# A change to a kernel

A Trainium2 kernel in raw Bass. Each change is traced through the code before it is run; then its result is given, and at the end why.

## The inputs

From the reference program:

~~~python
kernel_name = 'mk_xattn_ffn_d2_seqx_r4_8d9725'
~~~

The reference program's inputs, by name, type and shape:

~~~text
x: float32 [8, 512, 256]
ctx_1024: float32 [8, 512, 256]
mask_Bx1xSxS2_if1: int32 [8, 1, 512, 512]
L0_xattn_W_Q: float32 [16, 256, 64]
L0_xattn_W_K: float32 [16, 256, 64]
L0_xattn_W_V: float32 [16, 256, 64]
L0_xattn_W_O: float32 [16, 64, 256]
L0_xattn_b_Q: float32 [16, 64]
L0_xattn_b_K: float32 [16, 64]
L0_xattn_b_V: float32 [16, 64]
L0_xattn_b_O: float32 [256]
L0_ffn_rhs: float32 [256, 256]
L1_xattn_w_q: float32 [256, 256]
L1_xattn_w_k: float32 [256, 256]
L1_xattn_w_v: float32 [256, 256]
L1_xattn_w_o: float32 [256, 256]
L1_ffn_g1: float32 [256]
L1_ffn_g2: float32 [256]
L1_ffn_wq: float32 [256, 256]
L1_ffn_wk: float32 [256, 64]
L1_ffn_wv: float32 [256, 64]
L1_ffn_wo: float32 [256, 256]
L1_ffn_gate: float32 [256, 4]
L1_ffn_w1: float32 [4, 256, 768]
L1_ffn_w2: float32 [4, 768, 256]
L1_ffn_w3: float32 [4, 256, 768]
~~~

## The kernel

This version passes the check below. Parts that the changes do not touch are left out, as marked.

~~~python
from contextlib import ExitStack
import concourse.bass as bass
from concourse import mybir
F32 = mybir.dt.float32
F32R = mybir.dt.float32r
BF16 = mybir.dt.bfloat16
FP8 = mybir.dt.float8e4
U16 = mybir.dt.uint16
I32 = mybir.dt.int32
U32 = mybir.dt.uint32
ACT = mybir.ActivationFunctionType
ALU = mybir.AluOpType
AX = mybir.AxisListType.X
P = 128
B, S, D = 8, 512, 256
TT = S // P
# ... lines 17 to 23 left out
ROWS_AT = {3: 0, 2: 512, 0: 1024, 1: 1280}
ROW_SETS = ((0, 1), (2,), (3,))
COLS_AT = {0: 0, 1: 512, 3: 896, 2: 1024}
class Steps:
    def __init__(self, engine, sem, per_batch=0, batch=None, passed=None, offset=0):
        self.engine, self.sem, self.per, self.batch = engine, sem, per_batch, batch
# ... lines 30 to 33 left out
    def wait(self):
        base = 0 if self.batch is None else self.batch * self.per
        self.engine.wait_ge(self.sem, base + self.n)
        if self.batch is not None:
            self.engine.sem_inc(self.passed, 1)
    def end(self):
        assert self.batch is None or self.n == self.last, (self.n, self.last)
# ... lines 41 to 122 left out
def phase_l0_attention(nc, X, consts, wts_ld, x, ctx, W_Q, W_K, W_V, W_O, b_Q, b_K, b_V, b_O):
    ident, identb, identr, mask_qk = (consts[n] for n in ("ident", "identb", "identr", "mask_qk"))
    SLOTS = 4
    N, NPAIR = B * H, H // 2
# ... lines 127 to 129 left out
    with ExitStack() as stack:
# ... lines 131 to 133 left out
        ps = stack.enter_context(nc.psum_tensor("l0_ps", [P, 4096], F32))
        ROWS, TURNED, MISC, OUT = 0, 1536, 3072, 3584
        PROBS_AT = (0, 128, 384, 768)
# ... lines 137 to 154 left out
        zT = sb("zT", [P, NPAIR, S])
# ... lines 156 to 213 left out
        def _(sp):
# ... lines 215 to 231 left out
            def spread(to, rows, pair, src, signal):
                for m in (2 * pair, 2 * pair + 1):
                    sp.dma_start(to[rows, m % SLOTS, :].bitcast(F32), src[half_of(m), pair % 2, :].bitcast(F32)
                                 ).then_inc(signal[pair % 2], 16)
            load_ctx(1)
            for n, i, h in steps(-LEAD):
                pair = queries_in(n)
                if pair is not None:
# ... lines 240 to 242 left out
                    spread(Q1, slice(0, DH0), pair, Q_hi, q_put)
                    sp.wait_ge(q_lo, pair + 1)
                    spread(Q1, slice(DH0, P), pair, Q_lo, q_put)
                pair = keys_in(n)
                if pair is not None:
                    sp.wait_ge(k_hi, pair + 1)
                    spread(K1, slice(0, DH0), pair, K_hi, k_put)
                    spread(K1, slice(DH0, P), pair, K_hi, k_put)
# ... lines 251 to 257 left out
        def _(pool):
# ... lines 259 to 273 left out
            def add_bias(i, t):
                pool.wait_ge(xn_ready, i + 1)
                xt = rows_of(X, i, t)
                pool.tensor_tensor(xt, xt, bo[:, :], ALU.add).then_inc(bias_added, 1)
# ... lines 278 to 298 left out
        def _(dve):
# ... lines 300 to 375 left out
            def take_turned(n):
# ... lines 377 to 379 left out
                dve.tensor_copy(probs[:, n % SLOTS, 1024:CAUSAL], ps[:, TURNED + 1024:TURNED + CAUSAL]).then_inc(taken_2, 1)
# ... lines 381 to 408 left out
            def add_out(i, quad, half):
# ... lines 410 to 414 left out
                dve.tensor_tensor(xb, xb, ps[:, OUT:OUT + 512], ALU.add).then_inc(x_done, 1)
            dve.wait_ge(tables_ready, 3)
            for n, i, h in steps(-LEAD):
# ... lines 418 to 421 left out
                if queries_in(n) is not None:
# ... lines 423 to 428 left out
                if keys_in(n) is not None:
# ... lines 430 to 436 left out
        def _(act):
            def copy_x(i):
# ... lines 439 to 441 left out
                at = MISC if i == 0 else OUT
                act.activation(xnT[:, i % 2, :, :].rearrange("p c n -> p (c n)"), ps[:, at:at + S].bitcast(BF16),
                               ACT.Copy).then_inc(xnT_ready, 1)
            def copy_ctx(i):
# ... lines 446 to 449 left out
                act.activation(ctxT[:, i % 2, :, :].rearrange("p c n -> p (c n)"), ps[:, OUT:OUT + S].bitcast(BF16),
                               ACT.Copy).then_inc(ctxT_ready, 1)
            def take_v(i, u):
# ... lines 453 to 455 left out
                at = TURNED + 512 * (u % 2) if i == 0 else OUT
                act.activation(V[:, i % 2, u // 2, u % 2 * 512:(u % 2 + 1) * 512], ps[:, at:at + 512], ACT.Copy
                               ).then_inc(v_taken, 1)
            def exponent(n):
                if n >= 2:
                    act.wait_ge(turned_2, n - 1)
                for k, blocks in enumerate(SETS):
                    act.wait_ge(max_ready, ALL_SETS * n + k + 1)
                    for qt in blocks:
                        at, to, w = ROWS + ROWS_AT[qt], PROBS_AT[qt], (qt + 1) * P
                        act.activation(row_probs[:, n % 2, to:to + w], ps[:, at:at + w], ACT.Exp,
# ... lines 467 to 482 left out
            def take_turned(n):
# ... lines 484 to 486 left out
                act.activation(probs[:, n % SLOTS, 0:1024], ps[:, TURNED:TURNED + 1024], ACT.Copy
                               ).then_inc(taken_013, 1)
            def take_z(p):
# ... lines 490 to 492 left out
                act.activation(zT[:, p % NPAIR, :], ps[:, OUT:OUT + S], ACT.Identity,
# ... lines 494 to 509 left out
            for n, i, h in steps(-LEAD):
                if keys_in(n) is not None:
# ... lines 512 to 514 left out
                if queries_in(n) is not None:
# ... lines 516 to 518 left out
                if pair_of(n) is not None:
# ... lines 520 to 528 left out
        def _(pe):
            def turn_x(i):
                pe.wait_ge(xn_ready, i + 1)
                at = MISC if i == 0 else OUT
                transposed(pe, ps[:, at:at + S].bitcast(BF16), xnb, identb).then_inc(turned_x, 1)
            def turn_ctx(i):
                pe.wait_ge(ctxb_ready, i + 1)
                transposed(pe, ps[:, OUT:OUT + S].bitcast(BF16), ctxb, identb).then_inc(turned_ctx, 1)
            def project_v(i, u):
                t, half = u // 2, u % 2
                at = TURNED + 512 * (u % 2) if i == 0 else OUT
# ... lines 540 to 584 left out
            def turn_probs(n):
# ... lines 586 to 590 left out
                for kbs, signal in (((0, 1, 3), turned_013), ((2,), turned_2)):
                    for kb in kbs:
                        for qt in range(kb, TT):
                            to, at = TURNED + COLS_AT[kb] + (qt - kb) * P, PROBS_AT[qt] + kb * P
                            mm = pe.transpose(ps[:, to:to + P], row_probs[:, n % 2, at:at + P], ident[:, :])
                    mm.then_inc(signal, 1)
            def weigh_v(p):
# ... lines 598 to 602 left out
                for kb in range(TT):
                    for e in range(2):
                        m = 2 * p + e
                        mm = pe.matmul(ps[e * DH0:(e + 1) * DH0, OUT + kb * P:OUT + S],
# ... lines 607 to 610 left out
            def project_out(i, quad, half):
                pe.wait_ge(z_ready, NPAIR * i + QUAD * (quad + 1))
                for p in range(QUAD * quad, QUAD * (quad + 1)):
                    for t in (0, 1):
                        q0 = (2 * half + t) * P
                        mm = pe.matmul(ps[:, OUT + t * D:OUT + (t + 1) * D], zT[:, p, q0:q0 + P], wo[:, p, :],
# ... lines 617 to 630 left out
            for n, i, h in steps(-LEAD):
                if keys_in(n) is not None:
# ... lines 633 to 635 left out
                if queries_in(n) is not None:
                    project_q(queries_in(n))
                for place in (FIRST, SECOND):
                    if place == SECOND and is_head(n):
                        turn_probs(n)
                    if place == FIRST and pair_of(n) is not None:
# ... lines 642 to 667 left out
GROUPS = H1 // GROUP
# ... lines 669 to 673 left out
PAIRS = H1 // 2
NP, NG = B * PAIRS, B * GROUPS
STACK_LD = 12 * 16
PACKED = GROUPS // 2
class PairHeads:
    def __init__(self, nc, stack, sem, causal, kv_heads, parts, wo):
        self.nc, self.sem, self.causal, self.kv_heads = nc, sem, causal, kv_heads
        self.parts, self.wo = parts, wo
        def sb(name, shape, dt=F32):
            return stack.enter_context(nc.sbuf_tensor(sem.phase + "_" + name, shape, dt))
        self.ps = stack.enter_context(nc.psum_tensor(sem.phase + "_ps", [P, 4096], F32))
        self.TURNED, self.OUT = 6 * BANK, 7 * BANK
        self.row_w = [(qt + 1) * P if causal else S for qt in range(TT)]
        self.first_q = [kb * P if causal else 0 for kb in range(TT)]
        if causal:
            self.cols_of, self.rows_of = [(0,), (1, 3), (2,)], [(3,), (2,), (1, 0)]
            self.probs_at, self.width = [0, 512, 1024, 896], CAUSAL
            self.turn_at, self.project_at, self.take_at = 1, (0, 1), (0, 0)
            self.weigh_at = {(0, 2): (0,), (1, 0): (1,), (1, 2): (2, 3)}
        else:
            self.cols_of, self.rows_of = [(0,), (1,), (2,), (3,)], [(0,), (1,), (2,), (3,)]
            self.probs_at, self.width = [0, 512, 1024, 1536], TT * S
            self.turn_at, self.project_at, self.take_at = 2, (1, 3), (1, 1)
            self.weigh_at = {(0, 1): (0,), (0, 3): (1,), (1, 0): (2,), (1, 1): (3,)}
        self.STAGES = len(self.cols_of)
        self.STEPS = NP + PAIRS + 2 + causal
        self.kv_group = kv_heads // GROUPS
        self.kv_slots = PAIRS if kv_heads == H1 else kv_heads
        self.units = [("rows", n, s) for n in range(2) for s in range(self.STAGES)]
        for n in range(NP):
            for s in range(self.STAGES):
                self.units += [("cols", n, s)] + ([("rows", n + 2, s)] if n + 2 < NP else [])
        self.unit = {u: k for k, u in enumerate(self.units)}
        self.QS = sb("QS", [P, PAIRS, S], F32R)
        self.KS = sb("KS", [P, self.kv_slots, S], F32R)
        self.QF = sb("QF", [P, 2, S], F32R)
        self.maxes = sb("maxes", [P, 3, (TT - 1) * (HALF + 1) + P], F32R)
        self.probs = sb("probs", [P, 4, 2, self.width])
        self.V = sb("V", [P, GROUPS, TT, self.kv_group, 2 * DH1])
        self.z_raw, self.sums = sb("z_raw", [P, S]), sb("sums", [P, S])
        self.z_odd, self.zT = sb("z_odd", [P, S]), sb("zT", [P, 2, PACKED, S])
        self.queries_set, self.keys_set = sem("queries_set"), sem("keys_set")
        self.stack_ld = [sem(f"stack_ld_{g}") for g in range(GROUPS)]
        self.v_ld = [sem(f"v_ld_{g}") for g in range(GROUPS)]
        self.rows_psum, self.row_max = sem("rows_psum"), sem("row_max")
        self.max_psum, self.max_taken = sem("max_psum"), sem("max_taken")
        self.cols_psum, self.probs_ready = sem("cols_psum"), sem("probs_ready")
        self.weighed, self.z_taken, self.sums_spread = sem("weighed"), sem("z_taken"), sem("sums_spread")
        self.log_ready, self.recip_ready = sem("log_ready"), sem("recip_ready")
        self.odd_ready, self.z_ready = sem("odd_ready"), sem("z_ready")
        self.out_psum, self.x_added = sem("out_psum"), sem("x_added")
    def maxima_after(self, n, s):
        return TT * n + sum(len(qts) for qts in self.rows_of[:s + 1])
    def probs_after(self, n, s):
        return self.STAGES * n + s + 1
    def at(self, kind, n, s):
        return 2 * BANK * (self.unit[kind, n, s] % 3)
# ... lines 731 to 736 stand in the diff
        g = n // 2 - 1 if n % 2 == 0 else (n - 1) // 2 - 1
        return g if 0 <= g < NG else None
    def group_taken_in(self, n):
        parity, _ = self.take_at
        g = (n - 3 - (1 - parity)) // 2
        return g if n % 2 == parity and 0 <= g < NG else None
    def clear_rows(self, eng, tile, g, value, signal, done=None):
        per = tile.shape[1] // GROUPS
        for e in range(2):
            eng.memset(tile[e * HALF:e * HALF + DH1, per * g:per * (g + 1), :].bitcast(F32), value).then_inc(signal, 1)
            if done is not None:
                eng.wait_ge(signal, done + e + 1)
    def set_queries(self, dve):
        self.clear_rows(dve, self.QS, 0, 0.0, self.queries_set)
    def set_keys(self, pool):
        self.clear_rows(pool, self.KS, 0, 1.0, self.keys_set, 0)
        pool.memset(self.maxes[:, :, :].bitcast(F32), 0.0).then_inc(self.keys_set, 1)
        pool.wait_ge(self.keys_set, 3)
        for g in range(1, GROUPS):
            self.clear_rows(pool, self.KS, g, 1.0, self.keys_set, self.set_before(g - 1))
            self.clear_rows(pool, self.QS, g, 0.0, self.keys_set, self.set_before(g - 1) + 2)
    def set_before(self, g):
        return 3 + 4 * g
    def load_group(self, sp, i, g, kinds=("q", "k")):
        if i:
            sp.wait_ge(self.cols_psum, self.probs_after(PAIRS * (i - 1) + 2 * g + 1, self.STAGES - 1))
        for to, what, per, order in (
                (self.QS, "q", 2, (0, 0, 1)), (self.KS, "k", 2 if self.kv_slots == PAIRS else 1, (0, 1, 0))):
            if what not in kinds:
                continue
            for e in range(2):
                for r, part in enumerate(order):
                    dst = to[e * HALF + (r + 1) * DH1:e * HALF + (r + 2) * DH1, :, :].bitcast(F32)
                    if per == 2:
                        rows = self.parts[what][i, part, 4 * g * DH1:4 * (g + 1) * DH1, :]
                        sp.dma_start(dst[:, 2 * g:2 * g + 2, :],
                                     rows.rearrange("(h e d) n -> e d h n", e=2, d=DH1)[e]
                                     ).then_inc(self.stack_ld[g], 16)
                    else:
                        sp.dma_start(dst[:, g, :], self.parts[what][i, part, g * DH1:(g + 1) * DH1, :]
                                     ).then_inc(self.stack_ld[g], 16)
    def load_values(self, sp, i, g):
        if i:
            sp.wait_ge(self.weighed, TT * (GROUPS * (i - 1) + g + 1))
        sp.dma_start(self.V[:, g, :, :, :].rearrange("p t h e -> p (t h e)"), self.parts["v"][i, g]
                     ).then_inc(self.v_ld[g], 16)
    def pe_program(self, pe, identb, identr, neg_ident, halves=None, masks=None, masks_ld=None,
                   wo_ld=None):
        ps = self.ps
        def keys_of(n):
            return (n % PAIRS) * self.kv_slots // PAIRS
        def wait_for_unit(kind, n, s):
            k = self.unit[kind, n, s]
            if k >= 3:
                was, m, r = self.units[k - 3]
                if was == "rows":
                    pe.wait_ge(self.row_max, self.maxima_after(m, r))
                else:
                    pe.wait_ge(self.probs_ready, self.probs_after(m, r))
        def score_rows(n, s):
            i, p, qts = n // PAIRS, n % PAIRS, self.rows_of[s]
# ... lines 798 to 804 left out
            to = self.at("rows", n, s)
            for qt in qts:
                w, off = self.row_w[qt], 2 * P * (qt != qts[0])
                for e in range(2):
                    half = slice(e * HALF, (e + 1) * HALF)
                    mm = pe.matmul(ps[:, to + e * BANK + off:to + e * BANK + off + w],
                                   self.QS[half, p, qt * P:(qt + 1) * P], self.KS[half, keys_of(n), 0:w],
                                   start=(qt == qts[0]), stop=not (masks or halves))
            if halves:
                pick, cut = halves
                for part in range(2):
                    for e in range(2):
                        half, diagonal = slice(e * HALF, (e + 1) * HALF), to + e * BANK + self.row_w[qts[0]] - P
                        mm = pe.matmul(ps[:, diagonal:diagonal + len(qts) * P].rearrange("p (b m) -> p b m", m=P),
                                       pick[half, part, :],
                                       cut[half, part, :].unsqueeze(1).to_broadcast([HALF, len(qts), P]),
                                       start=False, stop=(part == 1))
            if masks:
                for e in range(2):
                    mm = pe.matmul(ps[:, to + e * BANK:to + e * BANK + S], identb[:, :],
                                   masks[0][:, i % 2, qts[0], :], start=False, stop=True)
            mm.then_inc(self.rows_psum, 1)
        def turn_max(n):
            pe.matmul(ps[:, self.TURNED:self.TURNED + S], neg_ident[:, :], self.QS[:, n % PAIRS, :],
                      start=True, stop=False)
            pe.wait_ge(self.row_max, TT * (n + 1))
            for qt in range(TT):
                at, rows = qt * (HALF + 1), HALF + 1 if qt < TT - 1 else P
                mm = pe.matmul(ps[0:rows, self.TURNED + qt * P:self.TURNED + (qt + 1) * P],
                               self.maxes[:, n % 3, at:at + rows], identr[:, :], start=False, stop=(qt == TT - 1))
            mm.then_inc(self.max_psum, 1)
        def score_cols(n, s):
            if s == 0:
                pe.wait_ge(self.max_taken, n + 1)
            wait_for_unit("cols", n, s)
            to, kbs = self.at("cols", n, s), self.cols_of[s]
            for kb in kbs:
                q0, off = self.first_q[kb], self.probs_at[kb] - self.probs_at[kbs[0]]
                for e in range(2):
                    half = slice(e * HALF, (e + 1) * HALF)
                    mm = pe.matmul(ps[:, to + e * BANK + off:to + e * BANK + off + S - q0],
                                   self.KS[half, keys_of(n), kb * P:(kb + 1) * P], self.QF[half, n % 2, q0:S],
                                   start=(kb == kbs[0]), stop=not (masks or halves))
            if halves:
                pick, cut = halves
                for part in range(2):
                    for e in range(2):
                        half = slice(e * HALF, (e + 1) * HALF)
                        blocks = ps[:, to + e * BANK:to + (e + 1) * BANK].rearrange("p (b m) -> p b m", m=P)
                        mm = pe.matmul(blocks[:, 0:3 * len(kbs) - 2:3, :], cut[half, part, :],
                                       pick[half, part, :].unsqueeze(1).to_broadcast([HALF, len(kbs), P]),
                                       start=False, stop=(part == 1))
            if masks:
                for e in range(2):
                    mm = pe.matmul(ps[:, to + e * BANK:to + e * BANK + S], identb[:, :],
                                   masks[1][:, n // PAIRS % 2, kbs[0], :], start=False, stop=True)
            mm.then_inc(self.cols_psum, 1)
        def weigh(g, kb, n):
            if kb == 0:
                pe.wait_ge(self.probs_ready, self.probs_after(2 * g + 1, self.STAGES - 1))
# ... lines 865 to 872 stand in the diff
                               self.V[:, g % GROUPS, kb, j % self.kv_group, :],
                               self.probs[:, (2 * g + j // 2) % 4, j % 2, to:to + S - q0],
                               start=(kb == 0), stop=(kb == TT - 1))
            mm.then_inc(self.weighed, 1)
        def project_out(n):
            i, t = self.projection_at(n)
# ... lines 879 to 889 stand in the diff
        pe.wait_ge(self.keys_set, 3)
        for n in range(2):
            for s in range(self.STAGES):
                score_rows(n, s)
            if n == 0:
                turn_max(0)
        for n in range(self.STEPS):
            g = self.group_weighed_in(n)
            for s in range(self.STAGES):
                if n < NP:
                    score_cols(n, s)
                if n + 2 < NP:
                    score_rows(n + 2, s)
                if s == self.turn_at and n + 1 < NP:
                    turn_max(n + 1)
                if g is not None:
                    for kb in self.weigh_at.get((n % 2, s), ()):
                        weigh(g, kb, n)
                if self.project_at == (n % 2, s) and self.projection_at(n):
                    project_out(n)
    def dve_program(self, dve, add):
        ps = self.ps
        def row_max(n, s):
            if s == 0 and n >= 3:
                dve.wait_ge(self.max_psum, n - 2)
            dve.wait_ge(self.rows_psum, self.STAGES * n + s + 1)
            to, qts = self.at("rows", n, s), self.rows_of[s]
            for qt in qts:
                off, slot = 2 * P * (qt != qts[0]), qt * (HALF + 1)
                dve.tensor_reduce(self.maxes[:, n % 3, slot:slot + HALF + 1:HALF],
                                  ps[:, to:to + 2 * BANK].rearrange("p (e m) -> p e m", e=2
                                                                    )[:, :, off:off + self.row_w[qt]],
                                  AX, ALU.max).then_inc(self.row_max, 1)
        def take(g):
            dve.wait_ge(self.weighed, TT * (g + 1))
            if g:
                dve.wait_ge(self.z_ready, g)
            dve.tensor_copy(self.z_raw[:, :], ps[:, self.OUT:self.OUT + S]).then_inc(self.z_taken, 1)
        def spread(g):
            dve.wait_ge(self.z_taken, g + 1)
            dve.stream_shuffle(self.sums[:, :], self.z_raw[:, :], [DH1 * (1 - g % 2)] * 32
                               ).then_inc(self.sums_spread, 1)
        dve.wait_ge(self.keys_set, 3)
        for n in range(2):
            for s in range(self.STAGES):
                row_max(n, s)
        for n in range(self.STEPS + 1):
            g = self.group_taken_in(n)
            for s in range(self.STAGES):
                if n + 2 < NP:
# ... lines 940 to 950 stand in the diff
        def take_max(n):
            act.wait_ge(self.max_psum, n + 1)
            act.activation(self.QF[:, n % 2, :], ps[:, self.TURNED:self.TURNED + S], ACT.Copy, scale=-1.0
                           ).then_inc(self.max_taken, 1)
        def exponent(n, s):
            act.wait_ge(self.cols_psum, self.probs_after(n, s))
            if s == 0 and n >= 4:
                act.wait_ge(self.weighed, TT * ((n - 4) // 2 + 1))
            at, kbs = self.at("cols", n, s), self.cols_of[s]
            to, w = self.probs_at[kbs[0]], sum(S - self.first_q[kb] for kb in kbs)
            act.activation(self.probs[:, n % 4, :, to:to + w],
                           ps[:, at:at + 2 * BANK].rearrange("p (e m) -> p e m", e=2)[:, :, 0:w], ACT.Exp,
                           scale=DH1 ** -0.5).then_inc(self.probs_ready, 1)
        def invert_sums(g):
            act.wait_ge(self.sums_spread, g + 1)
            act.activation(self.sums[:, :], self.sums[:, :], ACT.Ln).then_inc(self.log_ready, 1)
            act.wait_ge(self.log_ready, g + 1)
            act.activation(self.sums[:, :], self.sums[:, :], ACT.Exp, scale=-1.0, bias=keep[:, g % 2:g % 2 + 1]
                           ).then_inc(self.recip_ready, 1)
        take_max(0)
        for n in range(NP + 3):
            for s in range(self.STAGES):
                if n < NP:
                    exponent(n, s)
                if s == self.turn_at and n + 1 < NP:
                    take_max(n + 1)
                if n >= 4 and n % 2 == 0 and s == (2 if self.causal else 1):
                    invert_sums(n // 2 - 2)
    def scale_z(self, pool, g):
        i = g // GROUPS
        to = self.zT[:, i % 2, g % GROUPS // 2, :]
        pool.wait_ge(self.recip_ready, g + 1)
        if g % 2 == 0:
            if i >= 2:
                pool.wait_ge(self.out_psum, TT * (i - 1))
            pool.tensor_tensor(to, self.z_raw[:, :], self.sums[:, :], ALU.mult).then_inc(self.z_ready, 1)
        else:
            pool.tensor_tensor(self.z_odd[:, :], self.z_raw[:, :], self.sums[:, :], ALU.mult
                               ).then_inc(self.odd_ready, 1)
            pool.wait_ge(self.odd_ready, g // 2 + 1)
            pool.wait_ge(self.z_ready, g)
            pool.tensor_tensor(to, to, self.z_odd[:, :], ALU.add).then_inc(self.z_ready, 1)
class Norm:
    def __init__(self, nc, stack, sem, name, eps, ahead=False):
        def sb(what, shape, dt=F32):
            return stack.enter_context(nc.sbuf_tensor(f"{sem.phase}_{name}_{what}", shape, dt))
        self.nth, self.eps = sem.nth, eps
        self.stats = sb("stats", [P, TT, 6])
        self.mean_var = sb("mean_var", [P, TT, 2])
        self.var_eps, self.rstd, self.square = sb("var_eps", [P, TT]), sb("rstd", [P, TT]), sb("square", [P, TT])
        self.stats_taken = sem(name + "_stats_taken", TT)
        self.var_ready, self.rstd_ready = sem(name + "_var_ready", TT), sem(name + "_rstd_ready", 1)
        self.pool_steps, self.scaled = sem(name + "_pool_steps", 1), sem(name + "_scaled", TT, ahead=ahead)
        self.square_steps = sem(name + "_square_steps", 2)
    def statistics(self, dve, i, passed, src):
# ... lines 1006 to 1035 left out
def phase_ffn_l1_projections(nc, X, consts, mask_ld, ctx, mask, rhs, w_q, w_k, w_v, w_o, woT, parts, masks,
# ... lines 1037 to 1039 left out
    with ExitStack() as stack:
# ... lines 1041 to 1044 left out
        ps = stack.enter_context(nc.psum_tensor("kv_ps", [P, 4096], F32))
# ... lines 1046 to 1079 left out
        CTX, QUANT, FFN, KEYS, VALUES, MASK = 0, 0, (512, 3072), 1024, 2048, 3584
        QUERIES, TURNED = KEYS, VALUES
# ... lines 1082 to 1089 left out
        def _(sp):
# ... lines 1091 to 1105 left out
            def body(j, i, has_next):
# ... lines 1107 to 1124 left out
                if j is not None:
# ... lines 1126 to 1135 left out
        def _(pool):
# ... lines 1137 to 1143 left out
            def body(j, i, has_next):
# ... lines 1145 to 1148 left out
                if j is not None:
# ... lines 1150 to 1178 left out
        def _(pe):
# ... lines 1180 to 1210 left out
            def turn_x(j):
                pe.wait_ge(q_norm.scaled, nth(j, q_norm.scaled, TT))
                pe.wait_ge(v_ready, nth(j, v_ready, 1))
                transposed(pe, ps[:, TURNED:TURNED + DC * S], q_xn, ident).then_inc(x_turned, 1)
# ... lines 1215 to 1222 left out
            def body(j, i, has_next):
# ... lines 1224 to 1230 left out
                for m in range(DC):
                    if j is not None:
# ... lines 1233 to 1238 left out
                if j is not None:
# ... lines 1240 to 1243 left out
                if j is not None:
# ... lines 1245 to 1264 left out
        def _(act):
# ... lines 1266 to 1273 left out
            def copy_x(j):
                act.wait_ge(x_turned, nth(j, x_turned, 1))
                act.wait_ge(q_proj, nth(j, q_proj, 0))
                act.activation(q_xT[:, :], ps[:, TURNED:TURNED + DC * S], ACT.Copy).then_inc(xT_ready, 1)
# ... lines 1278 to 1283 left out
            def body(j, i, has_next):
# ... lines 1285 to 1292 left out
                if j is not None:
# ... lines 1294 to 1297 left out
                if j is not None:
# ... lines 1299 to 1310 left out
        def _(dve):
# ... lines 1312 to 1358 left out
            def body(j, i, has_next):
# ... lines 1360 to 1362 left out
                def x_rows(t, n=1):
                    return rows_of(X, 0, t, n) if j is None else rows_of(X, j, TT + t, n)
                norm.scale(dve, i, nt, x_rows)
                if j is not None:
# ... lines 1367 to 1392 left out
                if j is not None:
# ... lines 1394 to 1408 left out
            scale_x(B - 1)
            low_queries(B - 1)
            dve.wait_ge(q_lo_ready, DC * (B + 1))
            setup(dve.tensor_reduce(lowest[:, :], lowest_of[:, :], AX, ALU.min))
            setup.wait()
            dve.sem_inc(steps_ps, 1)
            dve.wait_ge(lowest_turned, 1)
            setup(dve.tensor_reduce(lowest_row[:, :], ps[0:1, KEYS:KEYS + P], AX, ALU.min))
            setup.wait()
            setup(dve.tensor_scalar(any_masked[:, :], lowest_row[:, :], 0.0, None, ALU.is_lt))
            setup.wait()
def phase_l1_attention(nc, X, consts, woT, parts, masks, any_masked):
    identb, identr, neg_ident = (consts[n] for n in ("identb", "identr", "neg_ident"))
    with ExitStack() as stack:
        sem = Signals(nc, stack, "l1")
        heads = PairHeads(nc, stack, sem, causal=False, kv_heads=H1, parts=parts, wo=woT)
        mask_rows, mask_cols = (stack.enter_context(nc.sbuf_tensor("l1_" + n, [P, 2, TT, S], BF16))
                                for n in ("mask_rows", "mask_cols"))
        masks_ld = sem("masks_ld")
        stack.callback(sem.clear)
        block = stack.enter_context(nc.Block())
        @block.sync
        def _(sp):
            def load_masks(i):
                if i >= 2:
                    sp.wait_ge(heads.row_max, TT * PAIRS * (i - 1))
                    sp.wait_ge(heads.probs_ready, heads.STAGES * PAIRS * (i - 1))
                for n, dst in enumerate((mask_rows, mask_cols)):
                    sp.dma_start(dst[:, i % 2, :, :].rearrange("p t n -> p (t n)"), masks[i, n]).then_inc(masks_ld, 16)
            for i in range(B):
                for g in range(GROUPS):
                    heads.load_group(sp, i, g, ("q",) if i == 0 and g == 0 else ("q", "k"))
                    if g == 0:
                        load_masks(i)
                    heads.load_values(sp, i, g)
        @block.gpsimd
        def _(pool):
            heads.set_keys(pool)
            for g in range(NG):
                heads.scale_z(pool, g)
        @block.tensor
        def _(pe):
            masks_there = pe.value_load(any_masked[0:1, 0:1], min_val=0, max_val=1)
            with pe.If(masks_there > 0):
                heads.pe_program(pe, identb, identr, neg_ident, masks=(mask_rows, mask_cols), masks_ld=masks_ld)
            with pe.If(masks_there < 1):
                heads.pe_program(pe, identb, identr, neg_ident)
        @block.scalar
        def _(act):
            heads.load_group(act, 0, 0, ("k",))
            act.preload_act_table_set("natural_log_exp_and_others")
            heads.act_program(act, consts["keep"])
        @block.vector
        def _(dve):
            heads.set_queries(dve)
# ... lines 1464 to 1470 stand in the diff
    KV = 4
    KW = KV * DH1
    with ExitStack() as stack:
        def sb(name, shape, dt=F32):
            return stack.enter_context(nc.sbuf_tensor("rp_" + name, shape, dt))
        sem = Signals(nc, stack, "rp")
        nth = sem.nth
        ps = stack.enter_context(nc.psum_tensor("rp_ps", [P, 4096], F32))
        norm_a, norm_b = Norm(nc, stack, sem, "a", LN_EPS), Norm(nc, stack, sem, "b", RMS_EPS)
        wq, wq_turned = sb("wq", [P, DC, D]), sb("wq_turned", [P, DC, D])
        wk, wk_turned, wv = sb("wk", [P, DC, KW]), sb("wk_turned", [P, DC, KW]), sb("wv", [P, DC, KW])
        gain = sb("gain", [P, DC])
        cos_t, sin_t = sb("cos", [P, DC * S]), sb("sin", [P, DC * S])
        minus_half = sb("minus_half", [P, TT])
        xn, xT = sb("xn", [P, TT * D]), sb("xT", [P, DC * S])
        q_cos, q_sin = sb("q_cos", [P, DC * S]), sb("q_sin", [P, DC * S])
        k_cos, k_sin = sb("k_cos", [P, S]), sb("k_sin", [P, S])
        q_hi, q_lo = sb("q_hi", [P, DC * S], F32R), sb("q_lo", [P, DC * S], F32R)
        k_hi, k_lo = sb("k_hi", [P, S], F32R), sb("k_lo", [P, S], F32R)
        V = sb("V", [P, GROUPS, TT, 1, 2 * DH1])
        built, wts_ld, wts_ready, passed = sem("built"), sem("wts_ld"), sem("wts_ready"), sem("passed")
        x_turned, xT_ready = sem("x_turned", 1), sem("xT_ready", 1)
        proj = sem("proj", 3)
        k_made, q_made = sem("k_made", 2), sem("q_made", 2)
        k_ready, q_ready = sem("k_ready", 1, ahead=True), sem("q_ready", 1, ahead=True)
        v_ready = sem("v_ready", 1, ahead=True)
        hi_ready, lo_ready = sem("hi_ready", 2), sem("lo_ready", 2, ahead=True)
        written = sem("written", 5 * 16, ahead=True)
        QUERIES, KEYS, TURNED = 0, 2048, 3072
        VALUES = TURNED
        N_LD = 4 + 2 * DC
        stack.callback(sem.clear)
        block = stack.enter_context(nc.Block())
        @block.sync
        def _(sp):
            for w, dst in ((w_q, wq), (w_k, wk), (w_v, wv)):
                sp.dma_start(dst[:, :, :], w.rearrange("(c p) n -> p c n", p=P)).then_inc(wts_ld, 16)
            with nc.allow_non_contiguous_dma(reason="256 gains, once"):
                sp.dma_start(gain[:, :], g1.rearrange("(c p) -> p c", p=P)).then_inc(wts_ld, 16)
            for c in range(DC):
                sp.dma_start(cos_t[:, c * S:(c + 1) * S], cos).then_inc(wts_ld, 16)
                sp.dma_start(sin_t[:, c * S:(c + 1) * S], sin).then_inc(wts_ld, 16)
            sem.start(sp, written)
            with sp.Fori(0, B) as i:
                sp.wait_ge(hi_ready, nth(i, hi_ready, 1))
                sp.sem_inc(passed, 1)
                sp.wait_ge(lo_ready, nth(i, lo_ready, 1))
                sp.sem_inc(passed, 1)
                for n, part in enumerate((k_hi, k_lo)):
                    sp.dma_start(parts["k"][bass.ds(i, 1), n].rearrange("o p n -> p (o n)"),
                                 part[0:KW, :].bitcast(F32)).then_inc(written, 16)
                for n, (part, ready) in enumerate(((q_hi, hi_ready), (q_lo, lo_ready))):
                    sp.wait_ge(ready, nth(i, ready, 2))
                    sp.sem_inc(passed, 1)
                    sp.dma_start(parts["q"][bass.ds(i, 1), n].rearrange("o (c p) n -> p (o c) n", p=P),
# ... lines 1526 to 1540 left out
        def _(pe):
            pe.wait_ge(wts_ld, 16 * N_LD)
            pe.wait_ge(wts_ready, 1)
            with pe.Fori(0, B) as i:
                pe.wait_ge(norm_b.scaled, nth(i, norm_b.scaled, TT))
                pe.wait_ge(v_ready, nth(i, v_ready, 0))
                transposed(pe, ps[:, TURNED:TURNED + DC * S], xn, ident).then_inc(x_turned, 1)
# ... lines 1548 to 1569 left out
        def _(act):
# ... lines 1571 to 1573 left out
            def copy_x(i):
                act.wait_ge(x_turned, nth(i, x_turned, 1))
                for c in range(DC):
                    ins = act.activation(xT[:, c * S:(c + 1) * S], ps[:, TURNED + c * S:TURNED + (c + 1) * S],
# ... lines 1578 to 1643 left out
def phase_self_attention(nc, X, XP, norm, consts, out, w_o, parts):
    identb, identr, neg_ident, pick, cut = (consts[n] for n in ("identb", "identr", "neg_ident", "pick", "cut"))
    with ExitStack() as stack:
        sem = Signals(nc, stack, "sa")
        wo = stack.enter_context(nc.sbuf_tensor("sa_wo", [P, PACKED, D], F32))
        heads = PairHeads(nc, stack, sem, causal=True, kv_heads=4, parts=parts, wo=wo)
# ... lines 1650 to 1656 left out
        @block.sync
        def _(sp):
            def write_out(i):
                sp.wait_ge(sums_made, TT * (i + 1))
                sp.dma_start(out[i].rearrange("(t p) d -> p t d", p=P),
                             rows_of(X, i, 0, TT).rearrange("p (t d) -> p t d", t=TT)).then_inc(written, 16)
            for i in range(B):
                for g in range(GROUPS):
                    heads.load_group(sp, i, g, ("q",) if i == 0 and g == 0 else ("q", "k"))
                    if g == 0 and i >= 3:
                        write_out(i - 3)
                    heads.load_values(sp, i, g)
                if i == 0:
                    for h in range(H1):
                        at = 32 * (h % GROUP) + DH1 * (h // GROUP % 2)
                        sp.dma_start(wo[at:at + DH1, h // GROUP // 2, :], w_o[h * DH1:(h + 1) * DH1, :]).then_inc(wts_ld, 16)
            for i in range(B - 3, B):
                write_out(i)
            sp.wait_ge(written, 16 * B)
        @block.gpsimd
        def _(pool):
            pool.memset(norm.minus_half[:, :], -0.5).then_inc(half_set, 1)
            heads.set_keys(pool)
            pool.wait_ge(half_set, 1)
            def add_both(i, t, nth_sum):
                pool.wait_ge(heads.x_added, nth_sum)
                xt = rows_of(X, i, t)
                pool.tensor_tensor(xt, xt, rows_of(XP, i, t), ALU.add).then_inc(sums_made, 1)
            for n in range(heads.STEPS):
                g = n // 2 - 2
                if heads.projection_at(n):
                    add_both(*heads.projection_at(n), heads.projected_before(n + 1))
                if n % 2 == 0 and 0 <= g < NG:
                    heads.scale_z(pool, g)
                if heads.projection_at(n - 1):
                    i, t = heads.projection_at(n - 1)
                    if i >= 1 and t == 1:
                        norm.root(pool, i - 1, var_ready, TT * i, square_steps, 3 * (i - 1), rstd_ready)
                    if i >= 1 and t == 2:
                        pool.wait_ge(rstd_ready, i)
                        pool.wait_ge(sums_made, TT * i)
                        for k in range(TT * (i - 1), TT * i):
                            norm.scale(pool, XP, k, scaled)
            pool.wait_ge(scaled, NORMED)
        @block.tensor
        def _(pe):
            heads.pe_program(pe, identb, identr, neg_ident, halves=(pick, cut), wo_ld=wts_ld)
        @block.scalar
        def _(act):
            heads.load_group(act, 0, 0, ("k",))
            act.preload_act_table_set("natural_log_exp_and_others")
            heads.act_program(act, consts["keep"])
        @block.vector
        def _(dve):
            heads.set_queries(dve)
# ... lines 1712 to 1718 stand in the diff
                    dve.bn_aggr(norm.mean_var[:, k - 2, :], norm.stats[:, k - 2, :]).then_inc(var_ready, 1)
                if 0 <= k - 1 < NORMED:
                    dve.wait_ge(heads.x_added, k)
                    dve.bn_stats(norm.stats[:, k - 1, :], XP[:, (k - 1) * D:k * D]).then_inc(stats_taken, 1)
            heads.dve_program(dve, add)
class TokenNorm:
    def __init__(self, nc, stack):
        def sb(name, shape):
            return stack.enter_context(nc.sbuf_tensor("tn_" + name, shape, F32))
        G = B * TT
        self.stats, self.mean_var = sb("stats", [P, G, 6]), sb("mean_var", [P, G, 2])
        self.square, self.rstd, self.minus_half = sb("square", [P, G]), sb("rstd", [P, G]), sb("minus_half", [P, G])
    def root(self, pool, i, var_ready, vars_before, steps, steps_before, rstd_ready):
        at = slice(TT * i, TT * (i + 1))
        mean, var, square = self.mean_var[:, at, 0], self.mean_var[:, at, 1], self.square[:, at]
        pool.wait_ge(var_ready, vars_before)
        pool.tensor_tensor(square, mean, mean, ALU.mult).then_inc(steps, 1)
        pool.wait_ge(steps, steps_before + 1)
        pool.tensor_tensor(square, square, var, ALU.add).then_inc(steps, 1)
        pool.wait_ge(steps, steps_before + 2)
        pool.tensor_scalar(square, square, RMS_EPS, None, ALU.add).then_inc(steps, 1)
        pool.wait_ge(steps, steps_before + 3)
        pool.tensor_tensor(self.rstd[:, at], square, self.minus_half[:, at], ALU.pow).then_inc(rstd_ready, 1)
    def scale(self, engine, XP, g, scaled):
        row = XP[:, g * D:(g + 1) * D]
        engine.tensor_scalar(row, row, self.rstd[:, g:g + 1], None, ALU.mult).then_inc(scaled, 1)
class Routing:
    ROWS, HALF = 512, 256
    RT = ROWS // P
    WHOLE = 2 * B * S // ROWS
    SLOT_TILES = WHOLE + 3
    COLS = WHOLE * RT + 3 * HALF // P
    ORDER = [WHOLE, *range(WHOLE // 2), WHOLE + 1, *range(WHOLE // 2, WHOLE), WHOLE + 2]
    @classmethod
    def tiles_of(cls, j):
        return cls.RT if cls.ORDER[j] < cls.WHOLE else cls.HALF // P
    @classmethod
    def column_of(cls, j):
        k = cls.ORDER[j]
        return cls.RT * k if k < cls.WHOLE else cls.RT * cls.WHOLE + (k - cls.WHOLE) * cls.HALF // P
    @classmethod
    def tiles_before(cls, j):
        return sum(cls.tiles_of(i) for i in range(j))
    @classmethod
    def tiles_like(cls, j):
        return sum(cls.tiles_of(i) for i in range(j % 2, j + 1, 2))
    def __init__(self, nc, stack, sem, ps, free):
        def sb(name, shape, dt=F32):
            return stack.enter_context(nc.sbuf_tensor("rt_" + name, shape, dt))
        self.nc, self.sem, self.ps = nc, sem, ps
        G, E = self.G, self.E = B * TT, 4
        self.xT = free.rearrange("p (b n) -> p b n", b=2)
        self.logits, self.less_max, self.expo = (sb(n, [P, G, E]) for n in ("logits", "less_max", "expo"))
        self.beaten, self.better = sb("beaten", [P, G, E]), sb("better", [P, G, E, E])
        self.top, self.den, self.den_inv = (sb(n, [P, G]) for n in ("top", "den", "den_inv"))
        self.chosen, self.share, self.comb = (sb(n, [P, G, E]) for n in ("chosen", "share", "comb"))
        self.chosenb = sb("chosenb", [P, G, E], BF16)
        self.before, self.all = sb("before", [P, P], BF16), sb("all", [P, P], BF16)
# ... lines 1777 to 2035 left out
def phase_experts(nc, X, XP, norm, consts, row_ld, sum_ld, sum_out, rows, out, g2, gate, w1, w2, w3):
# ... lines 2037 to 2041 left out
    RT, ROWS = Routing.RT, Routing.ROWS
    tiles_of, column_of, tiles_before, tiles_like = Routing.tiles_of, Routing.column_of, Routing.tiles_before, Routing.tiles_like
    AHEAD, LAG = 5, 2
    with ExitStack() as stack:
# ... lines 2046 to 2048 left out
        ps = stack.enter_context(nc.psum_tensor("ex_ps", [P, 4096], F32))
        A, GB, OUT, TURN = 0, 1024, 2048, 3072
# ... lines 2051 to 2142 left out
        def _(pe):
# ... lines 2144 to 2158 left out
            def up(m):
# ... lines 2160 to 2164 left out
                for at, base in ((512, GB), (0, A)):
# ... lines 2166 to 2169 left out
                    for k, (w, x, c) in enumerate(passes):
                        if n == 0 and base == GB and w is w_hi:
                            part = x_hi_ready if x is x_hi else x_lo_ready
# ... lines 2173 to 2176 left out
            def down(m):
# ... lines 2178 to 2183 left out
                for t in range(tiles_of(j)):
                    for k, (hh, w) in enumerate(((h_hi, w_hi), (h_hi, w_lo), (h_lo, w_hi))):
                        mm = pe.matmul(ps[:, OUT + t * D:OUT + (t + 1) * D], hh[:, m % (LAG + 1), t * P:(t + 1) * P],
# ... lines 2187 to 2236 left out
        def _(dve):
# ... lines 2238 to 2268 left out
            def add_tile(j):
# ... lines 2270 to 2272 left out
                for t in range(tiles_of(j)):
                    dve.scalar_tensor_tensor(out=acc[:, t, :], in0=ps[:, OUT + t * D:OUT + (t + 1) * D],
# ... lines 2275 to 2340 left out
def xattn_ffn_twice(nc, a, out):
    rows = nc.dram_tensor("rows", (B * S, D + 4), F32, kind="Internal").ap()
    with ExitStack() as stack:
# ... lines 2344 to 2348 left out
        with nc.sbuf_tensor("X", [P, B * TT * D], F32) as X:
            phase_l0_attention(nc, X, consts, pool_ld[0], a["x"], a["ctx_1024"], *(
                a["L0_xattn_" + n] for n in ("W_Q", "W_K", "W_V", "W_O", "b_Q", "b_K", "b_V", "b_O")))
            with (nc.sbuf_tensor("neg_ident", [P, P], F32R) as neg_ident, nc.sbuf_tensor("pick", [P, 2, P], BF16) as pick,
# ... lines 2353 to 2356 left out
                with (nc.sbuf_tensor("woT", [P, PACKED, D], F32) as woT,
# ... lines 2358 to 2397 left out
~~~

## The check

Each version is built for the chip and then run in the instruction-level simulator with its race detector on. The run must end, and the outputs must be finite and agree with the reference within bounds. A version can fail by a data race, a semaphore race, a deadlock, NaN or inf, wrong values, a read of memory that it has not written, or a refusal by the build. The simulator fills memory that was never written with NaN and refuses most reads of bytes that still belong to an earlier tile. The race detector takes semaphore waits and drains, with what follows from them, as order. Queue order serves between TensorE's matmuls and transposes, except in the row-tile case below; on another engine it does not order a compute instruction's write after an earlier compute instruction's read, whatever the distance. It also counts as data races, when nothing orders them, two engines on one PSUM bank and 32-partition quadrant, reads included; two matmuls from different row tiles of one tiling mode into one bank and quadrant; and two Pool instructions in which different Q7 cores both read or both write the same 16 partitions, the cores being counted from each operand's start partition. A wait on an engine's compute instruction covers its earlier compute instructions. Most reads of SBUF or PSUM bytes last written under another tensor's name are refused, padding included.

## Change 1, to the kernel above

~~~diff
--- before.py
+++ after.py
@@ -731,6 +731,9 @@
     def projection_at(self, n):
         m = n - (PAIRS + 3 + self.causal)
         return (m // PAIRS, m % PAIRS // 2) if m >= 0 and m % 2 == 0 and m // PAIRS < B else None
+    def out_at(self, k):
+        in_step = 2 * k + PAIRS + 3 + self.causal
+        return self.OUT if in_step < NP else self.TURNED + D * (k % 2)
     def projected_before(self, n):
         return sum(self.projection_at(k) is not None for k in range(n))
     def group_weighed_in(self, n):
@@ -865,8 +868,9 @@
                 pe.wait_ge(self.v_ld[g % GROUPS], 16 * (g // GROUPS + 1))
                 if g:
                     pe.wait_ge(self.z_taken, g)
-                if self.projected_before(n + self.causal):
-                    pe.wait_ge(self.x_added, self.projected_before(n + self.causal))
+                in_out = self.projected_before(min(n + self.causal, NP))
+                if in_out:
+                    pe.wait_ge(self.x_added, in_out)
             q0, to = self.first_q[kb], self.probs_at[kb]
             for j in range(GROUP):
                 mm = pe.matmul(ps[32 * j:32 * j + 32, self.OUT + q0:self.OUT + S],
@@ -879,11 +883,17 @@
             if wo_ld and (i, t) == (0, 0):
                 pe.wait_ge(wo_ld, 16 * H1)
             pe.wait_ge(self.z_ready, GROUPS * (i + 1))
-            pe.wait_ge(self.z_taken, min((n - 1 - self.causal) // 2, NG))
-            if self.projected_before(n):
-                pe.wait_ge(self.x_added, self.projected_before(n))
+            k = TT * i + t
+            to = self.out_at(k)
+            if to == self.OUT:
+                pe.wait_ge(self.z_taken, min((n - 1 - self.causal) // 2, NG))
+                if k:
+                    pe.wait_ge(self.x_added, k)
+            else:
+                pe.wait_ge(self.max_taken, NP)
+                pe.wait_ge(self.x_added, k - 1)
             for g in range(PACKED):
-                mm = pe.matmul(ps[:, self.OUT:self.OUT + D], self.zT[:, i % 2, g, t * P:(t + 1) * P],
+                mm = pe.matmul(ps[:, to:to + D], self.zT[:, i % 2, g, t * P:(t + 1) * P],
                                self.wo[:, g, :], start=(g == 0), stop=(g == PACKED - 1))
             mm.then_inc(self.out_psum, 1)
         pe.wait_ge(self.queries_set, 2)
@@ -940,11 +950,14 @@
                     row_max(n + 2, s)
                 if not self.causal and s == 0 and n and self.projection_at(n - 1):
                     add(*self.projection_at(n - 1), self.projected_before(n))
+                early = self.causal and n >= NP
+                if g is not None and early and s == self.take_at[1] + 1:
+                    spread(g)
                 if self.causal and s == 1 and self.projection_at(n):
                     add(*self.projection_at(n), self.projected_before(n + 1))
                 if g is not None and s == self.take_at[1]:
                     take(g)
-                if g is not None and s == self.take_at[1] + 1:
+                if g is not None and not early and s == self.take_at[1] + 1:
                     spread(g)
     def act_program(self, act, keep):
         ps = self.ps
@@ -1464,7 +1477,7 @@
             def add(i, t, nth_out):
                 dve.wait_ge(heads.out_psum, nth_out)
                 xt = rows_of(X, i, t)
-                dve.tensor_tensor(xt, xt, heads.ps[:, heads.OUT:heads.OUT + D], ALU.add).then_inc(heads.x_added, 1)
+                dve.tensor_tensor(xt, xt, heads.ps[:, heads.out_at(nth_out - 1):heads.out_at(nth_out - 1) + D], ALU.add).then_inc(heads.x_added, 1)
             heads.dve_program(dve, add)
 def phase_rotary_projections(nc, X, XP, consts, cos, sin, g1, w_q, w_k, w_v, parts):
     ident = consts["ident"]
@@ -1712,7 +1725,7 @@
             def add(i, t, nth_out):
                 dve.wait_ge(heads.out_psum, nth_out)
                 yt = rows_of(XP, i, t)
-                dve.tensor_tensor(yt, yt, heads.ps[:, heads.OUT:heads.OUT + D], ALU.add).then_inc(heads.x_added, 1)
+                dve.tensor_tensor(yt, yt, heads.ps[:, heads.out_at(nth_out - 1):heads.out_at(nth_out - 1) + D], ALU.add).then_inc(heads.x_added, 1)
                 k = TT * i + t
                 if 0 <= k - 2 < NORMED:
                     dve.wait_ge(stats_taken, k - 1)
~~~

### Trace

1. The diff, hunk by hunk.
 - 731: adds `out_at(k)`, which gives OUT, or `self.TURNED + D * (k % 2)` once the step of projection k is NP or more.
 - 865: the `weigh` wait on `x_added` is capped at projections before step NP.
 - 879: `project_out` writes `ps[:, to:to + D]`. In OUT it waits on `z_taken` and `x_added` k. In TURNED it waits on `max_taken` NP and `x_added` k - 1.
 - 940: in `dve_program`, for causal steps n >= NP, `spread(g)` moves ahead of `add`.
 - 1464 and 1712: both `add` closures read `out_at(nth_out - 1)`.

2. Constants. Wo rows at `32 * (h % GROUP) + DH1 * (...)`, four DH1 parts per HALF = 64 and D = 256 give DH1 = 16, H1 = 16, GROUP = 4, GROUPS = 4, PAIRS = 8, PACKED = 2, NP = 64, NG = 32. With BANK = 512 fp32, TURNED = 3072 is bank 6 and OUT = 3584 is bank 7. `ps` has 4096 columns, eight banks. The two late places are columns 3072..3327 and 3328..3583. Both lie in bank 6, on all 128 partitions. The operands stay legal: a 256-column fp32 output stays within one bank, and VectorE reads PSUM as its one PSUM input.

3. Index agreement. Non-causal: step 2k + 11, so `out_at` leaves OUT at k = 27 (step 65) and the last is k = 31 (step 73). STEPS = 74. Causal: step 2k + 12, leaving OUT at k = 26 (step 64), last k = 31 (step 74). STEPS = 75. `projection_at(n)` inverts this: m = n - 11 or n - 12, i = m // 8, t = m % 8 // 2, so k = 4i + t = m / 2. In `add`, `nth_out` is `projected_before(n)` for the projection at n - 1, or `projected_before(n + 1)` for the one at n: k + 1 both ways. Reader and writer therefore use the same address.

4. Does the cap in `weigh` drop a needed wait? `projected_before(64)` counts k = 0..26 non-causal (step 63 is k = 26) and k = 0..25 causal. These are exactly the projections still in OUT. Later ones leave bank 7, so bank 7 is still protected from their predecessors by `in_out`. This closes.

5. Is bank 6 free of the maxima when the first late projection writes? ScalarE's `take_max(n)` reads TURNED, and `pe.wait_ge(self.max_taken, NP)` demands all 64. `take_max(63)` stands at n = 62 in `act_program`, needing only `turn_max(63)`, also at n = 62 on PE. No cycle arises, and no ScalarE read remains in bank 6. k = 27 non-causal and k = 26 causal follow an add in OUT, bank 7, so no VectorE read of an earlier projection in bank 6 exists yet.

6. Does the early `spread` deadlock? For causal g = 31, `group_taken_in` gives (n - 4) // 2 with n = 66. `take(31)` runs at s = 0 and `spread(31)` at s = 1, so `z_taken` 32 comes from an earlier DVE instruction. Moving it ahead of `add` removes a dependency of the z chain on that add. The `sums` buffer's producers and consumers keep their `sums_spread` wait. This closes.

7. Second late projection, non-causal phase (it runs before the causal one). k = 28, i = 7, t = 0, step 67: `to` = 3072. Waits: `z_ready` 32, `max_taken` 64, `x_added` k - 1 = 27. That value covers adds 0..26. Add 27 reads `ps[:, 3328:3584]`, bank 6, after `out_psum` 28. Can PE write columns 3072..3327 while that read runs? The columns differ, but the bank and all four quadrants are the same. The Trainium skill's PSUM page says collisions go by bank and 32-partition quadrant, disjoint columns included, and the check counts such a pair as a data race.

8. Does another wait order add 27 before projection 28? `z_ready` 32 follows `scale_z(31)`, then `recip_ready` 32, `sums_spread` 32 and DVE's `spread(31)`. Non-causal `group_taken_in` with take_at (1, 1) gives g = 31 at n = 65, and spread at s = 2 of n = 65. Add 27 belongs to projection step 65, and stands at n = 66, s = 0: after `spread(31)` on DVE. The chain covers only what precedes the spread, so add 27 is outside it. `max_taken` 64 comes from step 62. The score calls stop at n < NP. The last weigh is g = 31, whose last piece by `weigh_at` falls in step 65 at the latest: `take(31)` at n = 65, s = 1 waits on `weighed` 128. Its `z_taken` wait of 31 is met by `take(30)`, earlier still. No wait orders it.

9. Further trips. k = 29 (step 69, 3328) waits `x_added` 28 and leaves add 28 (3072) unordered; k = 30 and 31 likewise. All of these have i = 7 and the same `z_ready` 32. The hazard holds four times in the non-causal phase.

10. Causal phase. k = 27 (i = 6, step 66) waits `x_added` 26, so add 26 at n = 64, s = 1, reading 3072..3327, is not covered. The weigh of g = 31 from step 64 on waits `z_taken` 31 from `take(30)` at n = 64, s = 0, before that add. `z_ready` 28 is older. k = 28 waits `z_ready` 32 through `spread(31)`, which at n = 66 now precedes add 27. The same pair recurs up to k = 31.

11. Left-out parts: the lines between the printed hunks of `group_weighed_in` and `act_program` do not put a wait into the printed body of `project_out`, and nothing printed after step 66 on PE waits on DVE except `x_added` k - 1.

12. Weighing. Same-address reuse of a half is two projections apart and covered by `x_added` k - 1. Deadlock and value errors find no support. The certain defect is ping-pong inside one bank: PE writes one half of bank 6 with nothing ordering DVE's read of the other half. It should be reported as a PSUM bank race, first in the non-causal attention at projection 28 against add 27.

Verdict before the run: it fails with a data race (chance of passing: 4 in 100).

### Result

The version failed with a data race.

~~~text
PsumBankConflict: PSUM bank conflict (core 0): PE WRITE(l1_ps) and the earlier DVE READ(l1_ps) both use PSUM bank 6, partitions 0-31, and nothing orders them: the earlier instruction is DVE instruction #2286 and engine PE is only synchronized with DVE instructions through #2285.
Prior Instruction I-23727 : DVE TensorTensor wait:S[l1_out_psum]>=28 out=[dt.float32@X_set+6912:[[8192, 128], [1, 256]]] in=[dt.float32@X_set+6912:[[8192, 128], [1, 256]], dt.float32@l1_ps_set+3328:[[4096, 128], [1, 256]]] op=AluOpType.add  update:S[l1_x_added]++1
Current Instruction I-22080 :  PE Matmult wait:S[l1_x_added]>=27 out=[dt.float32@l1_ps_set+3072:[[4096, 128], [1, 256]]] in=[dt.float32@woT_set:[[512, 128], [1, 256]], dt.float32@l1_zT_set+1024:[[2048, 128], [1, 128]]] start_tensor_calc=True stop_tensor_calc=False tile_size=(128, 128) tile_position=(0, 0) 
~~~

## Trying a fix

Steps 7 and 8 found this: DVE #2286 is add 27 (`l1_out_psum` 28, column 3328), and PE's write at 3072 is projection 28, waiting `l1_x_added` 27. A repair must separate banks, preserving the overlap; bank 5 needs only `probs_ready`. Both phases share `out_at`.

~~~diff
--- before.py
+++ after.py
@@ -734,5 +734,5 @@
     def out_at(self, k):
         in_step = 2 * k + PAIRS + 3 + self.causal
-        return self.OUT if in_step < NP else self.TURNED + D * (k % 2)
+        return self.OUT if in_step < NP else self.TURNED - BANK * (k % 2)
     def projected_before(self, n):
         return sum(self.projection_at(k) is not None for k in range(n))
@@ -892,4 +892,5 @@
             else:
                 pe.wait_ge(self.max_taken, NP)
+                pe.wait_ge(self.probs_ready, self.STAGES * NP)
                 pe.wait_ge(self.x_added, k - 1)
             for g in range(PACKED):
~~~

Late projections alternate banks 6 and 5, so the one add left uncovered by `x_added` k - 1 reads the other bank. Bank 5's last score reads are ordered by `probs_ready` and by the `row_max` wait in `turn_max(63)`. The added wait could deadlock, but `exponent(63, s)` needs only PE work through step 63 and projections begin at step 64 or 65. A hidden later race in the causal phase remains the main risk. Chance of passing: 90 in 100.

The patched version passed the check.

The run confirms that separate banks remove the reported pair, which lies in the non-causal phase, and that no such pair is left in the causal one; the patched version was not run on a chip. The patch cures the fault and keeps the overlap. The new `probs_ready` wait also precedes bank 6 writes, which do not need it: it can hold causal projection 26 back. For the bank 5 writes it adds no order, because `weigh(31, 0, 64)` has already made PE wait for the same count of `probs_ready` before projection 27 in either phase. "projections begin at step 64 or 65" is true only of those outside OUT; the first ones stand at steps 11 and 12.

## Why change 1 failed

The deciding rule comes from the message and the check, and agrees with the Trainium skill's PSUM page: two engines on one bank and 32-partition quadrant collide even at disjoint columns. Before the change every projection used OUT and waited for all earlier adds. The change put late projections in the two halves of bank 6 and left the add just before each one out of the `x_added` wait. A chip would be exposed too: the page measures a TensorE write against a VectorE read there as `PSUM_COLLISION` with wrong data when they overlap; no chip run was made.

The trace in hindsight. Steps 7 and 8 decided it. Step 10 is false for causal projection 28: at n = 66 Pool's `add_both` for projection 27 waits on `x_added` 28 before `scale_z(31)` raises `z_ready` to 32, so the `z_ready` 32 wait does order add 27 before projection 28. For the same reason step 6 is right only about the path through the spread: the z chain still depends on add 27 through Pool. Recounted: projections 28 to 31 give four non-causal pairs, and projections 27, 29, 30 and 31 give four causal ones. The sizes in step 2 (GROUP, HALF, H1) were inferred across left-out lines; the row lengths 512 and 2048 in the message bear out only PACKED = 2, and 6912 = 27 × 256 is the offset of add 27 in X. Step 11 does not rest on left-out lines: `project_out` is printed whole, and the left-out lines of `score_rows` last run at step 61, before projection 27 is issued. The message's "synchronized with DVE instructions through #2285" agrees for the non-causal pair. The causal pairs were not reached in the failing version, which stopped earlier; the patched version has neither set.

To carry over. When a PSUM output is double-buffered and its wait relaxed by one, check that the two buffers share no bank and 32-partition quadrant, or that another wait orders the accesses, since disjoint columns of one bank and quadrant still collide between any two of TensorE, ScalarE and VectorE.
